# First full hand-synchronised kernel for the two-layer graph network: one blocked sweep over the adjacency, a triangular second sweep, and both layer norms

A Trainium2 kernel in raw Bass, reviewed for correctness before it was run.

## The reference

~~~python
import numpy as np
import jax
import jax.numpy as jnp
def _softmax(x, axis=-1):
    return jax.nn.softmax(x, axis=axis)
def _gelu(x):
    return jax.nn.gelu(x, approximate=True)
def _silu(x):
    return jax.nn.silu(x)
def _sigmoid(x):
    return jax.nn.sigmoid(x)
def _layernorm(x, axis=-1, eps=1e-05):
    m = jnp.mean(x, axis=axis, keepdims=True)
    v = jnp.var(x, axis=axis, keepdims=True)
    return (x - m) / jnp.sqrt(v + eps)
def _scatter_add(tgt, idx, src, axis=0):
    return tgt.at[idx].add(src)
def _segment_sum(src, seg, n):
    return jax.ops.segment_sum(src, seg, n)
kernel_name = 'mk_adj_resnorm_d2_adj_r2_a3da42'
def setup_inputs(seed: int=0):
    np.random.seed(seed)
    _w = jnp.asarray
    def _rec_inputs():
        import jax
        import jax.numpy as jnp
        _gk = jax.random.key(seed)
        x = -9.806e-05 + 1 * jax.random.normal(jax.random.fold_in(_gk, 1), (4096, 64), jnp.float32)
        _a = jax.random.bernoulli(jax.random.fold_in(_gk, 2), 0.00390625, (4096, 4096))
        _a = jnp.logical_or(_a, jnp.swapaxes(_a, -1, -2))
        _a = jnp.logical_or(_a, jnp.eye(4096, dtype=bool))
        _af = _a.astype(jnp.float32)
        _af = _af * jax.random.uniform(jax.random.fold_in(_gk, 3), (4096, 4096), jnp.float32, 0.05, 5.41998)
        adj = _af
        return (x, adj)
    x, adj = _rec_inputs()
    def _L0_gnn_setup():
        import jax, jax.numpy as jnp
        import numpy as np
        N = 4096
        H = 64
        ALPHA = 0.2
        NEG_INF = -9000000000000000.0
        def gru_cell(x, h, w_ih, w_hh, b_ih, b_hh):
            gi = x @ w_ih.T + b_ih
            gh = h @ w_hh.T + b_hh
            ir, iz, inn = jnp.split(gi, 3, axis=1)
            hr, hz, hn = jnp.split(gh, 3, axis=1)
            r = jax.nn.sigmoid(ir + hr)
            z = jax.nn.sigmoid(iz + hz)
            n = jnp.tanh(inn + r * hn)
            return (1.0 - z) * n + z * h
        def gat(h, node_adj, edge_adj, W, a):
            hw = h @ W
            h_plus = (node_adj > 0).astype(hw.dtype) @ hw
            h_minus = (node_adj < 0).astype(hw.dtype) @ hw
            e_plus = jax.nn.leaky_relu(jnp.concatenate([h_plus, h_minus], axis=1) @ a, ALPHA)
            e_minus = jax.nn.leaky_relu(jnp.concatenate([h_minus, h_plus], axis=1) @ a, ALPHA)
            att = jnp.where(edge_adj > 0, e_plus, NEG_INF)
            att = jnp.where(edge_adj < 0, e_minus, att)
            att = jax.nn.softmax(att, axis=1)
            return att * edge_adj @ hw
        key = jax.random.key(seed)
        ks = jax.random.split(key, 12)
        f32 = jnp.float32
        inp = {'h': jax.random.normal(ks[0], (N, H), f32), 'node_adj': jax.random.normal(ks[1], (N, N), f32), 'edge_adj': jax.random.normal(ks[2], (N, N), f32), 'W_gat': jax.random.normal(ks[3], (H, H), f32) * (1.414 * np.sqrt(6.0 / (2 * H))), 'a_gat': jax.random.normal(ks[4], (2 * H, 1), f32) * (1.414 * np.sqrt(6.0 / (2 * H + 1))), 'w_ih_e': jax.random.normal(ks[5], (3 * H, 2 * H), f32) * 0.01, 'w_hh_e': jax.random.normal(ks[6], (3 * H, H), f32) * 0.01, 'b_ih_e': jnp.zeros((3 * H,), f32), 'b_hh_e': jnp.zeros((3 * H,), f32), 'w_ih_n': jax.random.normal(ks[7], (3 * H, H), f32) * 0.01, 'w_hh_n': jax.random.normal(ks[8], (3 * H, H), f32) * 0.01, 'b_ih_n': jnp.zeros((3 * H,), f32), 'b_hh_n': jnp.zeros((3 * H,), f32)}
        return inp
    _L0_gnn_all = _L0_gnn_setup()
    _L0_gnn_in = {k: v for k, v in _L0_gnn_all.items() if k in ('W_gat', 'a_gat', 'w_ih_e', 'w_hh_e', 'b_ih_e', 'b_hh_e', 'w_ih_n', 'w_hh_n', 'b_ih_n', 'b_hh_n')}
    del _L0_gnn_all
    def _L1_gnn_setup():
        import jax, jax.numpy as jnp
        import numpy as np
        N = 5000
        DIM = 64
        F_CONST = 1.0
        B_CONST = 0.1
        R_CONST = 0.01
        key = jax.random.key(seed)
        k1, k2 = jax.random.split(key)
        t = jnp.zeros((1,), dtype=jnp.float32)
        x = jax.random.uniform(k1, (N, DIM), dtype=jnp.float32)
        A = jax.random.uniform(k2, (N, N), dtype=jnp.float32)
        return {'t': t, 'x': x, 'A': A}
    _L1_gnn_all = _L1_gnn_setup()
    _L1_gnn_in = {k: v for k, v in _L1_gnn_all.items() if k in ('t',)}
    del _L1_gnn_all
    return {'x': x, 'adj': adj, 'L0_gnn_W_gat': _L0_gnn_in['W_gat'], 'L0_gnn_a_gat': _L0_gnn_in['a_gat'], 'L0_gnn_w_ih_e': _L0_gnn_in['w_ih_e'], 'L0_gnn_w_hh_e': _L0_gnn_in['w_hh_e'], 'L0_gnn_b_ih_e': _L0_gnn_in['b_ih_e'], 'L0_gnn_b_hh_e': _L0_gnn_in['b_hh_e'], 'L0_gnn_w_ih_n': _L0_gnn_in['w_ih_n'], 'L0_gnn_w_hh_n': _L0_gnn_in['w_hh_n'], 'L0_gnn_b_ih_n': _L0_gnn_in['b_ih_n'], 'L0_gnn_b_hh_n': _L0_gnn_in['b_hh_n'], 'L1_gnn_t': _L1_gnn_in['t']}
def reference(x, adj, L0_gnn_W_gat, L0_gnn_a_gat, L0_gnn_w_ih_e, L0_gnn_w_hh_e, L0_gnn_b_ih_e, L0_gnn_b_hh_e, L0_gnn_w_ih_n, L0_gnn_w_hh_n, L0_gnn_b_ih_n, L0_gnn_b_hh_n, L1_gnn_t):
    import jax
    import jax.numpy as jnp
    def _L0_gnn_ref(h, node_adj, edge_adj, W_gat, a_gat, w_ih_e, w_hh_e, b_ih_e, b_hh_e, w_ih_n, w_hh_n, b_ih_n, b_hh_n):
        import jax, jax.numpy as jnp
        import numpy as np
        N = 4096
        H = 64
        ALPHA = 0.2
        NEG_INF = -9000000000000000.0
        def gru_cell(x, h, w_ih, w_hh, b_ih, b_hh):
            gi = x @ w_ih.T + b_ih
            gh = h @ w_hh.T + b_hh
            ir, iz, inn = jnp.split(gi, 3, axis=1)
            hr, hz, hn = jnp.split(gh, 3, axis=1)
            r = jax.nn.sigmoid(ir + hr)
            z = jax.nn.sigmoid(iz + hz)
            n = jnp.tanh(inn + r * hn)
            return (1.0 - z) * n + z * h
        def gat(h, node_adj, edge_adj, W, a):
            hw = h @ W
            h_plus = (node_adj > 0).astype(hw.dtype) @ hw
            h_minus = (node_adj < 0).astype(hw.dtype) @ hw
            e_plus = jax.nn.leaky_relu(jnp.concatenate([h_plus, h_minus], axis=1) @ a, ALPHA)
            e_minus = jax.nn.leaky_relu(jnp.concatenate([h_minus, h_plus], axis=1) @ a, ALPHA)
            att = jnp.where(edge_adj > 0, e_plus, NEG_INF)
            att = jnp.where(edge_adj < 0, e_minus, att)
            att = jax.nn.softmax(att, axis=1)
            return att * edge_adj @ hw
        d_node = jnp.diag(node_adj)
        d_edge = jnp.diag(edge_adj)
        A_node = node_adj - jnp.diag(d_node)
        A_edge = edge_adj - jnp.diag(d_edge)
        node_support = jnp.concatenate([(A_node > 0).astype(h.dtype) @ h, (A_node < 0).astype(h.dtype) @ h], axis=1)
        edge_output = gru_cell(node_support, h, w_ih_e, w_hh_e, b_ih_e, b_hh_e)
        edge_support = gat(h, A_node, A_edge, W_gat, a_gat)
        node_output = gru_cell(edge_support, h, w_ih_n, w_hh_n, b_ih_n, b_hh_n)
        return d_edge[:, None] * edge_output + d_node[:, None] * node_output
    def _L1_gnn_ref(t, x, A):
        import jax, jax.numpy as jnp
        import numpy as np
        N = 5000
        DIM = 64
        F_CONST = 1.0
        B_CONST = 0.1
        R_CONST = 0.01
        Ax = A @ x
        outer = R_CONST * jnp.sum(x * Ax, axis=1, keepdims=True)
        return F_CONST - B_CONST * x - outer
    x = _layernorm(x + _L0_gnn_ref(x, adj, adj, L0_gnn_W_gat, L0_gnn_a_gat, L0_gnn_w_ih_e, L0_gnn_w_hh_e, L0_gnn_b_ih_e, L0_gnn_b_hh_e, L0_gnn_w_ih_n, L0_gnn_w_hh_n, L0_gnn_b_ih_n, L0_gnn_b_hh_n), axis=-1)
    x = _layernorm(x + _L1_gnn_ref(L1_gnn_t, x, adj), axis=-1)
    return x
_drawn_inputs = setup_inputs
def setup_inputs(seed=0):
    import zlib
    import numpy as np
    out = dict(_drawn_inputs(seed))
    spreads = {'L0_gnn_b_ih_e': (0.0, 0.1),
     'L0_gnn_b_hh_e': (0.0, 0.339),
     'L0_gnn_b_ih_n': (0.0, 0.1),
     'L0_gnn_b_hh_n': (0.0, 0.326)}
    factors = {'L0_gnn_w_hh_e': 3.096, 'L0_gnn_w_hh_n': 3.092}
    for name, (base, spread) in spreads.items():
        noise = np.random.default_rng([zlib.crc32(name.encode()), seed]).standard_normal(out[name].shape)
        drawn = base * np.exp(spread * noise) if base else spread * noise
        out[name] = jnp.asarray(drawn.astype(out[name].dtype))
    for name, factor in factors.items():
        out[name] = (out[name] * factor).astype(out[name].dtype)
    return out
~~~

## The kernel

A first version; none has passed the check yet.

The kernel streams the transposed adjacency through an eight-slot ring and splits each tile into float32r high and low parts. From these, one sweep accumulates the positive-neighbour sums, counts and weighted sums for each 512-row block. A per-block epilogue then runs both GRU cells, the closed-form softmax and the first layer norm. Because new features for earlier blocks are already available, the first sweep also accumulates the part of `A @ x1` below the block diagonal. A second sweep loads only the remaining 36 block pairs, finishing blocks from last to first and writing each through a double-buffered `res`. Negative edges are handled by a branch taken only when a block contains one.

~~~python
import concourse.bass as bass
from concourse import mybir
from contextlib import ExitStack
NEG_INF = -9.0e15
ALPHA = 0.2
EPS = 1e-5
AWAY = 1.0 + 2.0 ** -12
def gnn_ode_kernel(nc: bass.Bass, adj_t, x_rows_d, x_t_d, diag_d, gat_d, w_gat_t_d, w_plus_d,
                   w_minus_d, w_h_d, bias_d, out):
    fp32, f32r, i32 = mybir.dt.float32, mybir.dt.float32r, mybir.dt.int32
    ALU, ACT, AX = mybir.AluOpType, mybir.ActivationFunctionType, mybir.AxisListType
    BLOCKS, UNITS, P, UT, BI = adj_t.shape
    N = BLOCKS * BI
    TILES = N // P
    CH = BI // P
    UPB = UNITS // BLOCKS
    H = 64
    UW = UT * BI
    RAW = 8
    RING = 4
    ctx = ExitStack()
    with ctx:
        def sb(name, shape, dt=fp32):
            return ctx.enter_context(nc.sbuf_tensor(name, shape, dt))
        def sem(name):
            return ctx.enter_context(nc.semaphore(name))
        raw = sb("raw", [P, RAW, UW])
        mask = sb("mask", [P, RING, UW], f32r)
        hi = sb("hi", [P, RING, UW], f32r)
        lo = sb("lo", [P, RING, UW], f32r)
        h_split = sb("h_split", [P, TILES, 2 * H], f32r)
        x1_split = sb("x1_split", [P, TILES, 2 * H], f32r)
        x_rows = sb("x_rows", [P, TILES, H])
        x1_rows = sb("x1_rows", [P, TILES, H])
        ax_part = sb("ax_part", [P, BLOCKS, BI])
        diag = sb("diag", [P, TILES])
        xt_raw = sb("xt_raw", [P, BI])
        xt_hi = sb("xt_hi", [P, BI])
        xt_split = sb("xt_split", [P, BI], f32r)
        ones = sb("ones", [P, P], f32r)
        ident = sb("ident", [P, P])
        pair_ident = sb("pair_ident", [P, H])
        zero_w = sb("zero_w", [P, P], f32r)
        gat = sb("gat", [H, 3 * H + 2])
        w_gat_t = sb("w_gat_t", [H, 2 * H])
        w_plus = sb("w_plus", [P, 3 * H])
        w_minus = sb("w_minus", [P, 3 * H])
        w_value = sb("w_value", [P, 3 * H])
        a_plus = sb("a_plus", [P, 2])
        a_minus = sb("a_minus", [P, 2])
        w_h_raw = sb("w_h_raw", [P, 4 * P])
        w_h_hi = sb("w_h_hi", [P, 4 * P], f32r)
        w_h_lo = sb("w_h_lo", [P, 4 * P], f32r)
        bias_raw = sb("bias_raw", [H, 4 * P])
        bias_split = sb("bias_split", [H, 4 * P], f32r)
        plus_sb = sb("plus_sb", [P, BI])
        value_sb = sb("value_sb", [P, BI])
        count_sb = sb("count_sb", [1, BI])
        minus_sb = sb("minus_sb", [P, BI])
        nvalue_sb = sb("nvalue_sb", [P, BI])
        ncount_sb = sb("ncount_sb", [1, BI])
        gates = sb("gates", [P, CH, 4, P])
        vals = sb("vals", [P, CH, 448])
        above = sb("above", [P, UNITS])
        above_max = sb("above_max", [P, 1])
        above_all = sb("above_all", [1, 1])
        has_minus = sb("has_minus", [1, BLOCKS], i32)
        leaky = sb("leaky", [P, CH, 2])
        absent = sb("absent", [P, CH, 2])
        top = sb("top", [P, CH, 1])
        expo = sb("expo", [P, CH, 3])
        cnt = sb("cnt", [P, CH, 3])
        norm = sb("norm", [P, CH, 1])
        att = sb("att", [P, CH, 3])
        y = sb("y", [P, CH, H])
        sq = sb("sq", [P, CH, H])
        mean = sb("mean", [P, CH, 1])
        var = sb("var", [P, CH, 1])
        rstd = sb("rstd", [P, CH, 1])
        neg_half = sb("neg_half", [P, CH, 1])
        ax_sb = sb("ax_sb", [P, BI])
        res = sb("res", [P, 2, CH, H])
        c_raw = gates[:, 0:1].rearrange("p a b c -> p (a b c)")
        c_mask = sb("c_mask", [P, BI], f32r)
        c_hi = sb("c_hi", [P, BI], f32r)
        c_lo = sb("c_lo", [P, BI], f32r)
        bank = [ctx.enter_context(nc.psum_tensor(f"bank{n}", [P, BI], fp32)) for n in range(8)]
        PLUS, COUNT, VALUE, AX1 = bank[0:4]
        EA, EB = bank[4:6], bank[6:8]
        s_raw = [sem(f"s_raw{n}") for n in range(RAW)]
        s_setup_d = sem("s_setup_d")
        s_const = sem("s_const")
        s_w = sem("s_w")
        s_wsplit = sem("s_wsplit")
        s_tile = sem("s_tile")
        s_mask = sem("s_mask")
        s_hi = sem("s_hi")
        s_lo = sem("s_lo")
        s_free = sem("s_free")
        s_evac = sem("s_evac")
        s_above = sem("s_above")
        s_above_t = sem("s_above_t")
        s_flag = sem("s_flag")
        s_xt_d = sem("s_xt_d")
        s_xt = sem("s_xt")
        s_ep = sem("s_ep")
        s_ep_out = sem("s_ep_out")
        s_expo = sem("s_expo")
        s_exp = sem("s_exp")
        s_gin = sem("s_gin")
        s_act = sem("s_act")
        s_nin = sem("s_nin")
        s_var = sem("s_var")
        s_rstd = sem("s_rstd")
        s_x1 = sem("s_x1")
        s_dve = sem("s_dve")
        s_pool = sem("s_pool")
        c_dma = sem("c_dma")
        c_tile = sem("c_tile")
        c_dve = sem("c_dve")
        c_chain = sem("c_chain")
        c_used = sem("c_used")
        c_out = sem("c_out")
        s_hi2 = sem("s_hi2")
        s_lo2 = sem("s_lo2")
        s_free2 = sem("s_free2")
        s_ax = sem("s_ax")
        s_ax_sb = sem("s_ax_sb")
        s_fin = sem("s_fin")
        s_fin_rd = sem("s_fin_rd")
        s_res = sem("s_res")
        s_out = sem("s_out")
        PAIRS = [(J, I) for J in reversed(range(BLOCKS)) for I in range(J + 1)]
        UNITS2 = [(J, I, h) for J, I in PAIRS for h in range(UPB)]
        LOADS1 = BLOCKS * UNITS
        block = ctx.enter_context(nc.Block())
        def bc(ap, n):
            return ap.to_broadcast([P, CH, n])
        @block.sync
        def _(eng):
            def load(slot, src):
                eng.dma_start(raw[:, slot, :], src.rearrange("p t i -> p (t i)")).then_inc(s_raw[slot], 16)
            eng.dma_start(x_rows[:, :, :], x_rows_d).then_inc(s_setup_d, 16)
            for u in range(RAW):
                load(u, adj_t[0, u, :, :, :])
            with eng.Fori(0, BLOCKS - 1) as I:
                for u in range(UNITS):
                    eng.wait_ge(s_lo, UNITS * I + u + 1)
                    n = u + RAW
                    if n < UNITS:
                        load(n % RAW, adj_t[I, n, :, :, :])
                    else:
                        load(n % RAW, adj_t[I + 1, n - UNITS, :, :, :])
            for u in range(UNITS - RAW):
                eng.wait_ge(s_lo, UNITS * (BLOCKS - 1) + u + 1)
                load(u % RAW, adj_t[BLOCKS - 1, u + RAW, :, :, :])
            for n, (J, I, h) in enumerate(UNITS2):
                if n < RAW:
                    eng.wait_ge(s_lo, LOADS1 - RAW + n + 1)
                else:
                    eng.wait_ge(s_lo2, n - RAW + 1)
                load(n % RAW, adj_t[I, UPB * J + h, :, :, :])
            for n in range(BLOCKS):
                J = BLOCKS - 1 - n
                eng.wait_ge(s_res, n + 1)
                eng.dma_start(out[J * BI:(J + 1) * BI, :].rearrange("(c p) f -> p c f", p=P),
                              res[:, n % 2, :, :]).then_inc(s_out, 16)
            eng.wait_ge(s_out, 16 * BLOCKS)
        @block.gpsimd
        def _(eng):
            eng.memset(ident[:, :], 0.0).then_inc(s_pool, 1)
            eng.memset(pair_ident[:, :], 0.0).then_inc(s_pool, 1)
            eng.memset(neg_half[:, :, :], -0.5).then_inc(s_const, 1)
            eng.wait_ge(s_pool, 2)
            eng.affine_select(out=ident[:, :], in_=ident[:, :], compare_op=ALU.not_equal, fill=1.0,
                              base=0, pattern=[[-1, P]], channel_multiplier=1).then_inc(s_const, 1)
            eng.affine_select(out=pair_ident[:, :], in_=pair_ident[:, :], compare_op=ALU.not_equal,
                              fill=1.0, base=0, pattern=[[-1, H]], channel_multiplier=1).then_inc(s_pool, 1)
            eng.wait_ge(s_pool, 3)
            eng.affine_select(out=pair_ident[:, :], in_=pair_ident[:, :], compare_op=ALU.not_equal,
                              fill=1.0, base=-H, pattern=[[-1, H]], channel_multiplier=1).then_inc(s_const, 1)
            POOL0, POOL_PER = 3, 2
            def zero_diagonal(ap, q, s):
                part = ap[:, q * P:(q + 1) * P]
                eng.affine_select(out=part, in_=part, compare_op=ALU.not_equal, fill=0.0, base=0,
                                  pattern=[[-1, P]], channel_multiplier=1).then_inc(s, 1)
            with eng.Fori(0, BLOCKS) as I:
                for u in range(UNITS):
                    eng.wait_ge(s_raw[u % RAW], 16 * ((UNITS // RAW) * I + u // RAW + 1))
                    with eng.If(I == u // UPB):
                        for t in range(UT):
                            zero_diagonal(raw[:, u % RAW, t * BI:(t + 1) * BI], UT * (u % UPB) + t, s_tile)
                    with eng.Else():
                        eng.sem_inc(s_tile, UT)
                eng.dma_start(xt_raw[:, :], x_t_d[I]).then_inc(s_xt_d, 16)
                eng.wait_ge(s_xt_d, 16 * (I + 1))
                eng.wait_ge(s_ep, CH * I)
                eng.tensor_copy(xt_split[:, :], xt_raw[:, :]).then_inc(s_pool, 1)
                eng.wait_ge(s_pool, POOL_PER * I + POOL0 + 1)
                eng.tensor_copy(xt_hi[H:P, :], xt_split[H:P, :].bitcast(fp32)).then_inc(s_pool, 1)
                eng.wait_ge(s_pool, POOL_PER * I + POOL0 + 2)
                eng.tensor_tensor(xt_split[H:P, :], xt_raw[H:P, :], xt_hi[H:P, :],
                                  ALU.subtract).then_inc(s_xt, 1)
                eng.wait_ge(s_flag, I + 1)
                flag = eng.value_load(has_minus[0:1, bass.ds(I, 1)])
                with eng.If(flag > 0):
                    for J in range(BLOCKS):
                        for q in range(CH):
                            k = CH * J + q
                            eng.wait_ge(c_used, TILES * I + k)
                            eng.dma_start(c_raw, adj_t[I, k // UT, :, k % UT, :]).then_inc(c_dma, 16)
                            eng.wait_ge(c_dma, 16 * (TILES * I + k + 1))
                            with eng.If(I == J):
                                zero_diagonal(c_raw, q, c_tile)
                            with eng.Else():
                                eng.sem_inc(c_tile, 1)
                with eng.Else():
                    eng.sem_inc(c_dma, 16 * TILES)
                    eng.sem_inc(c_tile, TILES)
                eng.wait_ge(s_var, I + 1)
                eng.tensor_tensor(rstd[:, :, :], var[:, :, :], neg_half[:, :, :], ALU.pow).then_inc(s_rstd, 1)
            for n in range(BLOCKS):
                eng.wait_ge(s_var, BLOCKS + n + 1)
                eng.tensor_tensor(rstd[:, :, :], var[:, :, :], neg_half[:, :, :], ALU.pow).then_inc(s_rstd, 1)
        @block.scalar
        def _(eng):
            eng.dma_start(gat[:, :], gat_d).then_inc(s_setup_d, 16)
            eng.dma_start(w_gat_t[:, :], w_gat_t_d).then_inc(s_setup_d, 16)
            eng.dma_start(w_plus[:, :], w_plus_d).then_inc(s_setup_d, 16)
            eng.dma_start(w_minus[:, :], w_minus_d).then_inc(s_setup_d, 16)
            eng.dma_start(w_h_raw[:, :], w_h_d).then_inc(s_setup_d, 16)
            eng.dma_start(bias_raw[:, :], bias_d).then_inc(s_setup_d, 16)
            eng.dma_start(diag[:, :], diag_d).then_inc(s_setup_d, 16)
            eng.wait_ge(s_setup_d, 8 * 16)
            eng.activation(h_split[:, :, 0:H], x_rows[:, :, :], ACT.Copy).then_inc(s_wsplit, 1)
            eng.activation(w_h_hi[:, :], w_h_raw[:, :], ACT.Copy).then_inc(s_wsplit, 1)
            with eng.Fori(0, BLOCKS) as I:
                for u in range(UNITS):
                    g = UNITS * I + u
                    eng.wait_ge(s_tile, UT * (g + 1))
                    eng.wait_ge(s_free, g + 1)
                    eng.activation(hi[:, u % RING, :], raw[:, u % RAW, :], ACT.Copy,
                                   scale=AWAY).then_inc(s_hi, 1)
                eng.wait_ge(s_free, UNITS * (I + 1) + RING)
                eng.activation(plus_sb[:, :], PLUS[:, :], ACT.Copy).then_inc(s_evac, 1)
                eng.activation(ax_part[:, bass.ds(I, 1), :].rearrange("p a i -> p (a i)"), AX1[:, :],
                               ACT.Copy).then_inc(s_evac, 1)
                eng.wait_ge(s_flag, I + 1)
                flag = eng.value_load(has_minus[0:1, bass.ds(I, 1)])
                for c in range(CH):
                    eng.wait_ge(s_ep, CH * I + c + 1)
                    eng.activation(gates[:, c, :, :].rearrange("p g n -> p (g n)"), EA[c % 2][:, :],
                                   ACT.Copy).then_inc(s_ep_out, 1)
                    with eng.If(flag > 0):
                        eng.activation(vals[:, c, :], EB[c % 2][:, 0:448], ACT.Copy).then_inc(s_ep_out, 1)
                    with eng.Else():
                        eng.activation(vals[:, c, 0:195], EB[c % 2][:, 0:195], ACT.Copy).then_inc(s_ep_out, 1)
                eng.wait_ge(s_expo, I + 1)
                eng.activation(expo[:, :, :], expo[:, :, :], ACT.Exp).then_inc(s_exp, 1)
                eng.wait_ge(s_gin, I + 1)
                eng.activation(gates[:, :, 0:2, :], gates[:, :, 0:2, :], ACT.Tanh,
                               scale=0.5).then_inc(s_act, 1)
                eng.wait_ge(s_nin, I + 1)
                eng.activation(gates[:, :, 2, :], gates[:, :, 2, :], ACT.Tanh).then_inc(s_act, 1)
            fin = 0
            for n, (J, I, h) in enumerate(UNITS2):
                eng.wait_ge(s_raw[n % RAW], 16 * (LOADS1 // RAW + n // RAW + 1))
                eng.wait_ge(s_free2, n + 1)
                eng.activation(hi[:, n % RING, :], raw[:, n % RAW, :], ACT.Copy).then_inc(s_hi2, 1)
                if I == J and h == UPB - 1:
                    eng.wait_ge(s_ax, fin + 1)
                    if fin:
                        eng.wait_ge(s_fin, fin)
                    eng.activation(ax_sb[:, :], bank[J][:, :], ACT.Copy).then_inc(s_ax_sb, 1)
                    fin += 1
        @block.vector
        def _(eng):
            eng.wait_ge(s_setup_d, 8 * 16)
            eng.memset(mask[:, 0, 0:P].bitcast(fp32), 1.0).then_inc(s_dve, 1)
            eng.memset(zero_w[:, :].bitcast(fp32), 0.0).then_inc(s_const, 1)
            eng.memset(bias_split[:, :].bitcast(fp32), 0.0).then_inc(s_dve, 1)
            eng.wait_ge(s_dve, 2)
            eng.tensor_copy(ones[:, :], mask[:, 0, 0:P].bitcast(fp32)).then_inc(s_const, 1)
            eng.wait_ge(s_wsplit, 2)
            eng.tensor_tensor(h_split[:, :, H:2 * H], x_rows[:, :, :], h_split[:, :, 0:H].bitcast(fp32),
                              ALU.subtract).then_inc(s_wsplit, 1)
            eng.tensor_tensor(w_h_lo[:, :], w_h_raw[:, :], w_h_hi[:, :].bitcast(fp32),
                              ALU.subtract).then_inc(s_wsplit, 1)
            eng.tensor_copy(bias_split[0:2, :], bias_raw[0:2, :]).then_inc(s_wsplit, 1)
            eng.tensor_copy(bias_split[32:34, :], bias_raw[32:34, :]).then_inc(s_dve, 1)
            eng.wait_ge(s_dve, 3)
            eng.tensor_tensor(bias_split[32:34, :], bias_raw[32:34, :], bias_split[32:34, :].bitcast(fp32),
                              ALU.subtract).then_inc(s_wsplit, 1)
            eng.wait_ge(s_w, 1)
            eng.tensor_copy(w_value[:, :], EA[0][:, 0:3 * H]).then_inc(s_wsplit, 1)
            eng.tensor_copy(a_plus[:, :], EA[0][:, 3 * H:3 * H + 2]).then_inc(s_wsplit, 1)
            eng.tensor_copy(a_minus[:, 0:1], EA[0][:, 3 * H + 1:3 * H + 2]).then_inc(s_wsplit, 1)
            eng.tensor_copy(a_minus[:, 1:2], EA[0][:, 3 * H:3 * H + 1]).then_inc(s_wsplit, 1)
            BASE = 3
            PER_BLOCK = 34
            links = [0]
            def link(ins, at):
                links[0] += 1
                ins.then_inc(s_dve, 1)
                eng.wait_ge(s_dve, at + links[0])
            def layer_norm(at, norm_before):
                link(eng.reduce_sum(mean[:, :, :], y[:, :, :], AX.X), at)
                link(eng.tensor_scalar(mean[:, :, :], mean[:, :, :], 1.0 / H, None, ALU.mult), at)
                link(eng.tensor_tensor(y[:, :, :], y[:, :, :], bc(mean[:, :, :], H), ALU.subtract), at)
                link(eng.tensor_tensor(sq[:, :, :], y[:, :, :], y[:, :, :], ALU.mult), at)
                link(eng.reduce_sum(var[:, :, :], sq[:, :, :], AX.X), at)
                eng.tensor_scalar(var[:, :, :], var[:, :, :], 1.0 / H, EPS, ALU.mult, ALU.add).then_inc(s_var, 1)
                eng.wait_ge(s_rstd, norm_before + 1)
            with eng.Fori(0, BLOCKS) as I:
                for u in range(UNITS):
                    g = UNITS * I + u
                    eng.wait_ge(s_tile, UT * (g + 1))
                    eng.wait_ge(s_free, g + 1)
                    eng.tensor_scalar(mask[:, u % RING, :], raw[:, u % RAW, :], 0.0, None,
                                      ALU.is_gt).then_inc(s_mask, 1)
                    eng.wait_ge(s_hi, g + 1)
                    eng.tensor_tensor_reduce(out=lo[:, u % RING, :], in0=raw[:, u % RAW, :],
                                             in1=hi[:, u % RING, :].bitcast(fp32), scale=1.0, scalar=-3.0e38,
                                             op0=ALU.subtract, op1=ALU.max,
                                             accum_out=above[:, u:u + 1]).then_inc(s_lo, 1)
                at = PER_BLOCK * I + BASE
                links[0] = 0
                eng.wait_ge(s_free, UNITS * (I + 1) + RING)
                eng.tensor_copy(value_sb[:, :], VALUE[:, :]).then_inc(s_evac, 1)
                eng.tensor_copy(count_sb[:, :], COUNT[0:1, :]).then_inc(s_evac, 1)
                eng.wait_ge(s_lo, UNITS * (I + 1))
                eng.reduce_max(above_max[:, :], above[:, :], AX.X).then_inc(s_above, 1)
                eng.wait_ge(s_above_t, I + 1)
                link(eng.reduce_max(above_all[:, :], EB[0][0:1, 0:P], AX.X), at)
                eng.tensor_scalar(has_minus[0:1, bass.ds(I, 1)], above_all[:, :], 0.0, None,
                                  ALU.is_gt).then_inc(s_flag, 1)
                eng.wait_ge(s_flag, I + 1)
                flag = eng.value_load(has_minus[0:1, bass.ds(I, 1)])
                with eng.If(flag > 0):
                    with eng.Fori(0, TILES) as k:
                        n = TILES * I + k
                        eng.wait_ge(c_tile, n + 1)
                        eng.wait_ge(c_used, n)
                        eng.tensor_scalar(c_mask[:, :], c_raw, 0.0, None, ALU.is_lt).then_inc(c_dve, 1)
                        eng.tensor_scalar(c_hi[:, :], c_raw, 0.0, None, ALU.min).then_inc(c_dve, 1)
                        eng.wait_ge(c_dve, 3 * n + 2)
                        eng.scalar_tensor_tensor(c_lo[:, :], c_raw, 0.0, c_hi[:, :].bitcast(fp32),
                                                 ALU.min, ALU.subtract).then_inc(c_dve, 1)
                    eng.wait_ge(c_used, TILES * (I + 1))
                    eng.tensor_copy(minus_sb[:, :], EA[0][:, :]).then_inc(c_out, 1)
                    eng.tensor_copy(ncount_sb[:, :], EA[1][0:1, :]).then_inc(c_out, 1)
                    eng.tensor_copy(nvalue_sb[:, :], EB[1][:, :]).then_inc(c_out, 1)
                with eng.Else():
                    eng.sem_inc(c_dve, 3 * TILES)
                    eng.sem_inc(c_out, 3)
                eng.wait_ge(s_ep_out, 2 * CH * (I + 1))
                link(eng.tensor_copy(cnt[:, :, 0:1], vals[:, :, 194:195]), at)
                with eng.If(flag > 0):
                    eng.tensor_copy(cnt[:, :, 1:2], vals[:, :, 195:196]).then_inc(s_dve, 1)
                with eng.Else():
                    eng.memset(cnt[:, :, 1:2], 0.0).then_inc(s_dve, 1)
                links[0] += 1
                eng.wait_ge(s_dve, at + links[0])
                link(eng.tensor_tensor(cnt[:, :, 2:3], cnt[:, :, 0:1], cnt[:, :, 1:2], ALU.add), at)
                link(eng.tensor_scalar(cnt[:, :, 2:3], cnt[:, :, 2:3], -1.0, float(N), ALU.mult, ALU.add), at)
                link(eng.scalar_tensor_tensor(leaky[:, :, :], vals[:, :, 192:194], ALPHA, vals[:, :, 192:194],
                                              ALU.mult, ALU.max), at)
                link(eng.tensor_scalar(absent[:, :, :], cnt[:, :, 0:2], 0.0, 4 * NEG_INF, ALU.is_le, ALU.mult), at)
                link(eng.tensor_tensor(leaky[:, :, :], leaky[:, :, :], absent[:, :, :], ALU.add), at)
                link(eng.tensor_tensor(top[:, :, :], leaky[:, :, 0:1], leaky[:, :, 1:2], ALU.max), at)
                link(eng.tensor_scalar(top[:, :, :], top[:, :, :], NEG_INF, None, ALU.max), at)
                link(eng.tensor_tensor(expo[:, :, 0:2], leaky[:, :, :], bc(top[:, :, :], 2), ALU.subtract), at)
                eng.tensor_scalar(expo[:, :, 2:3], top[:, :, :], -1.0, NEG_INF, ALU.mult, ALU.add).then_inc(s_expo, 1)
                eng.wait_ge(s_exp, I + 1)
                link(eng.tensor_tensor(cnt[:, :, :], cnt[:, :, :], expo[:, :, :], ALU.mult), at)
                link(eng.reduce_sum(norm[:, :, :], cnt[:, :, :], AX.X), at)
                link(eng.reciprocal(norm[:, :, :], norm[:, :, :]), at)
                link(eng.tensor_tensor(att[:, :, 0:2], expo[:, :, 0:2], bc(norm[:, :, :], 2), ALU.mult), at)
                link(eng.tensor_tensor(att[:, :, 2:3], att[:, :, 1:2], att[:, :, 0:1], ALU.subtract), at)
                for c in range(CH):
                    g3 = gates[:, c, 0:3, H:P]
                    v3 = vals[:, c, 0:3 * H].rearrange("p (g f) -> p g f", g=3)
                    eng.scalar_tensor_tensor(g3, v3, att[:, c, 0:1], g3, ALU.mult, ALU.add).then_inc(s_dve, 1)
                links[0] += CH
                eng.wait_ge(s_dve, at + links[0])
                with eng.If(flag > 0):
                    for c in range(CH):
                        g3 = gates[:, c, 0:3, H:P]
                        v3 = vals[:, c, 256:256 + 3 * H].rearrange("p (g f) -> p g f", g=3)
                        eng.scalar_tensor_tensor(g3, v3, att[:, c, 2:3], g3, ALU.mult, ALU.add).then_inc(c_chain, 1)
                with eng.Else():
                    eng.sem_inc(c_chain, CH)
                eng.wait_ge(c_chain, CH * (I + 1))
                eng.sem_inc(s_gin, 1)
                eng.wait_ge(s_act, 2 * I + 1)
                link(eng.scalar_tensor_tensor(gates[:, :, 3, :], gates[:, :, 0, :], 1.0, gates[:, :, 3, :],
                                              ALU.add, ALU.mult), at)
                eng.scalar_tensor_tensor(gates[:, :, 2, :], gates[:, :, 3, :], 0.5, gates[:, :, 2, :],
                                         ALU.mult, ALU.add).then_inc(s_nin, 1)
                eng.wait_ge(s_act, 2 * I + 2)
                xb = x_rows[:, bass.ds(CH * I, CH), :]
                for net in range(2):
                    eng.tensor_tensor(gates[:, :, 3, net * H:(net + 1) * H], xb,
                                      gates[:, :, 2, net * H:(net + 1) * H], ALU.subtract).then_inc(s_dve, 1)
                links[0] += 2
                eng.wait_ge(s_dve, at + links[0])
                link(eng.scalar_tensor_tensor(gates[:, :, 1, :], gates[:, :, 1, :], 1.0, gates[:, :, 3, :],
                                              ALU.add, ALU.mult), at)
                link(eng.scalar_tensor_tensor(gates[:, :, 2, :], gates[:, :, 1, :], 0.5, gates[:, :, 2, :],
                                              ALU.mult, ALU.add), at)
                link(eng.tensor_tensor(y[:, :, :], gates[:, :, 2, 0:H], gates[:, :, 2, H:P], ALU.add), at)
                link(eng.tensor_tensor(y[:, :, :], y[:, :, :],
                                       diag[:, bass.ds(CH * I, CH)].rearrange("p (c o) -> p c o", o=1).to_broadcast([P, CH, H]),
                                       ALU.mult), at)
                link(eng.tensor_tensor(y[:, :, :], y[:, :, :], xb, ALU.add), at)
                layer_norm(at, I)
                x1b = x1_rows[:, bass.ds(CH * I, CH), :]
                link(eng.tensor_tensor(x1b, y[:, :, :], bc(rstd[:, :, :], H), ALU.mult), at)
                x1h = x1_split[:, bass.ds(CH * I, CH), 0:H]
                eng.tensor_copy(x1h, x1b).then_inc(s_x1, 1)
                eng.wait_ge(s_x1, 2 * I + 1)
                eng.tensor_tensor(x1_split[:, bass.ds(CH * I, CH), H:2 * H], x1b, x1h.bitcast(fp32),
                                  ALU.subtract).then_inc(s_x1, 1)
            assert links[0] == PER_BLOCK, links[0]
            links[0] = 0
            at = BASE + PER_BLOCK * BLOCKS
            def finish(n):
                J = BLOCKS - 1 - n
                x1b = x1_rows[:, CH * J:CH * (J + 1), :]
                eng.wait_ge(s_fin, n + 1)
                axp = bank[BLOCKS - 1][:, 0:CH * H].rearrange("p (c f) -> p c f", c=CH)
                eng.tensor_tensor(sq[:, :, :], axp, x1b, ALU.mult).then_inc(s_fin_rd, 1)
                eng.wait_ge(s_fin_rd, n + 1)
                link(eng.reduce_sum(mean[:, :, :], sq[:, :, :], AX.X), at)
                link(eng.tensor_scalar(mean[:, :, :], mean[:, :, :], 0.01, None, ALU.mult), at)
                link(eng.tensor_scalar(y[:, :, :], x1b, -0.1, 1.0, ALU.mult, ALU.add), at)
                link(eng.tensor_tensor(y[:, :, :], y[:, :, :], bc(mean[:, :, :], H), ALU.subtract), at)
                link(eng.tensor_tensor(y[:, :, :], y[:, :, :], x1b, ALU.add), at)
                layer_norm(at, BLOCKS + n)
                if n >= 2:
                    eng.wait_ge(s_out, 16 * (n - 1))
                eng.tensor_tensor(res[:, n % 2, :, :], y[:, :, :], bc(rstd[:, :, :], H),
                                  ALU.mult).then_inc(s_res, 1)
            fin = 0
            for n, (J, I, h) in enumerate(UNITS2):
                eng.wait_ge(s_hi2, n + 1)
                eng.tensor_tensor(lo[:, n % RING, :], raw[:, n % RAW, :], hi[:, n % RING, :].bitcast(fp32),
                                  ALU.subtract).then_inc(s_lo2, 1)
                if I == J and h == UPB - 1:
                    finish(fin)
                    fin += 1
        @block.tensor
        def _(eng):
            def mm(bank_, w, v, start=False, stop=True):
                return eng.matmul(bank_, w, v, start=start, stop=stop, skip_group_check=True)
            eng.sem_inc(s_free, RING)
            eng.wait_ge(s_setup_d, 8 * 16)
            mm(EA[0][:, 0:3 * H + 2], w_gat_t[:, :], gat[:, :], start=True).then_inc(s_w, 1)
            eng.wait_ge(s_wsplit, 10)
            eng.wait_ge(s_const, 5)
            with eng.Fori(0, BLOCKS) as I:
                for u in range(UNITS):
                    g = UNITS * I + u
                    J = u // UPB
                    s = u % RING
                    if u == 0:
                        eng.wait_ge(s_evac, 4 * I)
                        eng.wait_ge(s_hi, g + 1)
                        mm(AX1[:, :], zero_w[:, :], hi[:, s, 0:BI], start=True)
                    eng.wait_ge(s_mask, g + 1)
                    for t in range(UT):
                        j = UT * u + t
                        v = slice(t * BI, (t + 1) * BI)
                        mm(PLUS[:, :], h_split[:, j, :], mask[:, s, v], start=(j == 0))
                        mm(COUNT[:, :], ones[:, :], mask[:, s, v], start=(j == 0))
                    eng.wait_ge(s_lo, g + 1)
                    if J < BLOCKS - 1:
                        with eng.If(I > J):
                            eng.wait_ge(s_x1, 2 * (J + 1))
                            for t in range(UT):
                                j = UT * u + t
                                v = slice(t * BI, (t + 1) * BI)
                                mm(AX1[:, :], x1_split[:, j, :], hi[:, s, v])
                                mm(AX1[:, :], x1_split[:, j, :], lo[:, s, v])
                    for t in range(UT):
                        j = UT * u + t
                        v = slice(t * BI, (t + 1) * BI)
                        mm(VALUE[:, :], h_split[:, j, :], hi[:, s, v], start=(j == 0))
                        last = mm(VALUE[:, :], h_split[:, j, :], lo[:, s, v])
                    last.then_inc(s_free, 1)
                eng.wait_ge(s_above, I + 1)
                eng.wait_ge(s_ep_out, 2 * CH * I)
                eng.transpose(EB[0][0:1, 0:P], above_max[:, :], ident[:, :]).then_inc(s_above_t, 1)
                eng.wait_ge(s_flag, I + 1)
                flag = eng.value_load(has_minus[0:1, bass.ds(I, 1)])
                with eng.If(flag > 0):
                    for k in range(TILES):
                        eng.wait_ge(c_dve, 3 * (TILES * I + k + 1))
                        mm(EA[0][:, :], h_split[:, k, :], c_mask[:, :], start=(k == 0))
                        mm(EA[1][:, :], ones[:, :], c_mask[:, :], start=(k == 0))
                        mm(EB[1][:, :], h_split[:, k, :], c_hi[:, :], start=(k == 0))
                        mm(EB[1][:, :], h_split[:, k, :], c_lo[:, :]).then_inc(c_used, 1)
                with eng.Else():
                    eng.sem_inc(c_used, TILES)
                eng.wait_ge(c_out, 3 * (I + 1))
                eng.wait_ge(s_evac, 4 * (I + 1))
                eng.wait_ge(s_xt, I + 1)
                for c in range(CH):
                    cs = slice(c * P, (c + 1) * P)
                    A, B = EA[c % 2], EB[c % 2]
                    gate3 = A[:, 0:3 * P].rearrange("p (g n) -> p g n", g=3)[:, :, 0:H]
                    if c >= 2:
                        eng.wait_ge(s_ep_out, 2 * (CH * I + c - 1))
                    mm(A[:, :], ones[0:H, :], bias_split[:, :], start=True)
                    mm(A[:, :], xt_split[:, cs], w_h_hi[:, :])
                    mm(A[:, :], xt_split[:, cs], w_h_lo[:, :])
                    mm(gate3, plus_sb[:, cs], w_plus[:, :].rearrange("p (g f) -> p g f", g=3))
                    with eng.If(flag > 0):
                        mm(gate3, minus_sb[:, cs], w_minus[:, :].rearrange("p (g f) -> p g f", g=3))
                        mm(B[:, 256:256 + 3 * H], nvalue_sb[:, cs], w_value[:, :], start=True)
                        mm(B[:, 195:196], ncount_sb[:, cs], ident[0:1, 0:1], start=True)
                        mm(B[:, 192:194], minus_sb[:, cs], a_minus[:, :], start=True)
                        mm(B[:, 192:194], plus_sb[:, cs], a_plus[:, :])
                    with eng.Else():
                        mm(B[:, 192:194], plus_sb[:, cs], a_plus[:, :], start=True)
                    mm(B[:, 194:195], count_sb[:, cs], ident[0:1, 0:1], start=True)
                    mm(B[:, 0:3 * H], value_sb[:, cs], w_value[:, :], start=True).then_inc(s_ep, 1)
            eng.sem_inc(s_free2, RING)
            eng.wait_ge(s_ep_out, 2 * CH * BLOCKS)
            eng.wait_ge(s_x1, 2 * BLOCKS)
            def finish(n):
                J = BLOCKS - 1 - n
                eng.wait_ge(s_ax_sb, n + 1)
                if n:
                    eng.wait_ge(s_fin_rd, n)
                for c in range(CH):
                    o = bank[BLOCKS - 1][:, c * H:(c + 1) * H]
                    mm(o, ax_part[:, J, c * P:(c + 1) * P], pair_ident[:, :], start=True)
                    last = mm(o, ax_sb[:, c * P:(c + 1) * P], pair_ident[:, :])
                last.then_inc(s_fin, 1)
            fin = 0
            for n, (J, I, h) in enumerate(UNITS2):
                s = n % RING
                eng.wait_ge(s_lo2, n + 1)
                for t in range(UT):
                    j = UT * (UPB * J + h) + t
                    v = slice(t * BI, (t + 1) * BI)
                    mm(bank[I][:, :], x1_split[:, j, :], hi[:, s, v], start=(J == BLOCKS - 1 and h == 0 and t == 0))
                    last = mm(bank[I][:, :], x1_split[:, j, :], lo[:, s, v])
                last.then_inc(s_free2, 1)
                if I == J and h == UPB - 1:
                    eng.wait_ge(s_free2, RING + n + 1)
                    eng.sem_inc(s_ax, 1)
                    finish(fin)
                    fin += 1
def kernel(x, adj, L0_gnn_W_gat, L0_gnn_a_gat, L0_gnn_w_ih_e, L0_gnn_w_hh_e, L0_gnn_b_ih_e,
           L0_gnn_b_hh_e, L0_gnn_w_ih_n, L0_gnn_w_hh_n, L0_gnn_b_ih_n, L0_gnn_b_hh_n, L1_gnn_t):
    import numpy as np
    import concourse.bacc as bacc
    from concourse.bass_utils import run_bass_kernel_spmd as run
    N, H = x.shape
    P, BI, UT = 128, 512, 2
    B = N // BI
    x, adj = np.asarray(x), np.asarray(adj)
    def gates(e, n, parts):
        e3, n3 = (np.asarray(a).T.reshape(-1, 3, H) for a in (e, n))
        full = np.zeros((e3.shape[0], 4, 2, H), np.float32)
        for third, part in enumerate(parts):
            full[:, part, 0] = e3[:, third]
            full[:, part, 1] = n3[:, third]
        return full.reshape(-1, 8 * H)
    w_ih_e = np.asarray(L0_gnn_w_ih_e).T
    w_h = gates(L0_gnn_w_hh_e, L0_gnn_w_hh_n, (0, 1, 3))
    b_hh = gates(np.asarray(L0_gnn_b_hh_e)[:, None], np.asarray(L0_gnn_b_hh_n)[:, None], (0, 1, 3))
    b_ih = gates(np.asarray(L0_gnn_b_ih_e)[:, None], np.asarray(L0_gnn_b_ih_n)[:, None], (0, 1, 2))
    bias = np.zeros((H, 8 * H), np.float32)
    bias[0:2] = bias[32:34] = np.concatenate([b_hh, b_ih])
    a = np.asarray(L0_gnn_a_gat).reshape(2, H).T
    w_gat_t = np.asarray(L0_gnn_W_gat).T
    xt = np.ascontiguousarray(x.T).reshape(H, B, BI).transpose(1, 0, 2)
    arrays = {
        "adj_t": adj.reshape(B, BI, N // (UT * P), UT, P).transpose(0, 2, 4, 3, 1),
        "x_rows_d": x.reshape(N // P, P, H).transpose(1, 0, 2),
        "x_t_d": np.concatenate([xt, xt], axis=1),
        "diag_d": np.diagonal(adj).reshape(N // P, P).T,
        "gat_d": np.concatenate([np.asarray(L0_gnn_w_ih_n).T, a], axis=1),
        "w_gat_t_d": np.concatenate([w_gat_t, w_gat_t], axis=1),
        "w_plus_d": np.concatenate([w_ih_e[:H], w_ih_e[:H]]),
        "w_minus_d": np.concatenate([w_ih_e[H:], w_ih_e[H:]]),
        "w_h_d": np.concatenate([w_h, w_h]),
        "bias_d": bias,
    }
    arrays = {name: np.ascontiguousarray(v) for name, v in arrays.items()}
    nc = bacc.Bacc("TRN2", target_bir_lowering=False, num_devices=1)
    args = [nc.dram_tensor(name, v.shape, mybir.dt.from_np(v.dtype), kind="ExternalInput").ap()
            for name, v in arrays.items()]
    out = nc.dram_tensor("out", (N, H), mybir.dt.float32, kind="ExternalOutput").ap()
    gnn_ode_kernel(nc, *args, out)
    return run(nc, [arrays], core_ids=[0]).results[0]["out"]
~~~

## The check

The check is the build for the chip, then a run in the instruction-level simulator with its race detector on. The run must end, and the outputs must be finite and agree with the reference within bounds. The ways it can end:

A. it passes
B. a data race: two accesses to the same memory (SBUF, PSUM or DRAM) that nothing orders, a PSUM bank conflict among them
C. a semaphore race: a wait that different increments can meet, or an increment or clear that is not ordered with a wait and can change what the wait sees
D. deadlock or hang: instructions wait on each other for ever, whether the build finds the cycle, the simulator stops, or the run times out
E. NaN or inf turns up in an output or on the way
F. wrong values: finite, but they differ from the reference by more than the check allows
G. a read of memory that was never written or still holds another tile's data, or an access out of bounds
H. the build refuses the kernel: no space, an operand or instruction that the hardware rules do not allow, or a check of the builder such as low-precision accumulation
I. the chip stops the program with an error

## The review, before the run

Sizes: BLOCKS=8, UNITS=16, UPB=2, CH=4, TILES=32, RAW=8, RING=4, and 72 entries in `UNITS2`.

**Output path of the second sweep (least trusted).** `res` has two slots. From its third call, the vector engine's `finish(n)` executes `eng.wait_ge(s_out, 16 * (n - 1))`. Only the sync queue increments `s_out`, and its output loop stands after the whole loop of second-sweep loads. Each of those loads from index 8 on waits on `eng.wait_ge(s_lo2, n - RAW + 1)`.

- The J=7 group has 16 units, J=6 has 14 and J=5 has 12, so `finish(2)` comes after unit 41.
- At that point `s_lo2` is 42, and the vector engine waits for `s_out` ≥ 16.
- Sync can issue load 49, which needs 42. Load 50 needs `s_lo2` ≥ 43.
- The 43rd increment belongs to unit 42, which the vector engine reaches only after `finish(2)`.
- The first output DMA needs `s_res` ≥ 1, long since met, but it sits behind loads 50 to 71 in the same in-order stream.

Vector waits for sync and sync waits for vector. No other engine raises `s_out` or `s_lo2`, so no timing avoids the cycle. The scalar and tensor engines then stall as well.

**`s_tile` on gpsimd.** Diagonal units increment it when each `affine_select` completes; other units use `eng.sem_inc(s_tile, UT)`. The Trainium skill's PSUM page says a sequencer instruction follows dispatch of earlier work, not its completion. Unit 2I+2 could therefore add its 2 while the selects of units 2I and 2I+1 are in flight, and satisfy their waits. The code guards this elsewhere by waiting on `c_chain` before `sem_inc(s_gin, 1)`. By estimate the selects finish well before either reader arrives, but a strict detector could object.

**First-sweep ring.** `s_free` starts at 4, and unit g waits for g+1, which is completion of unit g−4. The loads number 8 + 112 + 8 = 128, with one outstanding per `s_raw` slot. A raw slot is reloaded after `s_lo`, which follows both the mask and `s_hi`. Safe.

**PSUM.** `s_evac` gains four per block before banks 0–3 restart. Before `EA` and `EB` are reused across blocks, `wait_ge(s_ep_out, 2 * CH * I)` holds; within a block, c=2 waits for c=0's two copies. Each `start=True` on disjoint columns of one bank follows a finished group. In the second sweep, bank 7 is reused for `finish` after `s_ax_sb`, and later after `s_fin_rd`.

**Counts.** `s_wsplit` reaches 2+4+4=10, `s_const` reaches 5 and `s_setup_d` reaches 128. The per-block vector links total 34, matching the assertion. Every untaken branch supplies its increments.

**Space.** The SBUF tensors sum to about 209,700 bytes per partition, below the about 208 KiB that the skill's SBUF page leaves usable. It is tight but fits. The eight PSUM tensors use one bank each.

**Build rules.** `zero_w` and `bias_split` are zeroed through an fp32 view and then feed float32r matmuls, while `ones` goes through a copy. A producer-dtype check could refuse that. The gpsimd `ALU.pow` is also unconfirmed.

**Numerics and layout.** `hi + lo` recovers `raw`. `AWAY` keeps `lo` ≤ 0 for nonnegative input, so the negative branch is not taken. The absent-edge term gives exponent 0 rather than NaN. Columns of `vals` beyond 195 are not read when the flag is clear. Gate order, the tanh form of sigmoid, diagonal removal in layer one and its retention in layer two match the reference.

Chances: A 2%, B 4%, C 8%, D 74%, E 1%, F 2%, G 1%, H 7%, I 1%.

Forecast: D.

## The result

The version failed with a semaphore race.

~~~text
SemaphoreRace: Activation (I-1161) waits for semaphore $112 s_tile >= 2, which can be met by Pool (I-409) (incremented it to 1), Pool (I-410) (incremented it to 2) and also by Pool (I-428) (incremented it to 6), Pool (I-436) (incremented it to 8), Pool (I-444) (incremented it to 10), Pool (I-452) (incremented it to 12): on hardware the wait may pass after either.
~~~

## The repair

A later version passed the same check. Against the failing version:

~~~diff
--- before.py
+++ after.py
@@ -92,6 +92,7 @@
         s_const = sem("s_const")
         s_w = sem("s_w")
         s_wsplit = sem("s_wsplit")
+        s_diag = sem("s_diag")
         s_tile = sem("s_tile")
         s_mask = sem("s_mask")
         s_hi = sem("s_hi")
@@ -101,6 +102,7 @@
         s_above = sem("s_above")
         s_above_t = sem("s_above_t")
         s_flag = sem("s_flag")
+        s_seen = sem("s_seen")
         s_xt_d = sem("s_xt_d")
         s_xt = sem("s_xt")
         s_ep = sem("s_ep")
@@ -116,6 +118,7 @@
         s_dve = sem("s_dve")
         s_pool = sem("s_pool")
         c_dma = sem("c_dma")
+        c_diag = sem("c_diag")
         c_tile = sem("c_tile")
         c_dve = sem("c_dve")
         c_chain = sem("c_chain")
@@ -129,11 +132,13 @@
         s_fin = sem("s_fin")
         s_fin_rd = sem("s_fin_rd")
         s_res = sem("s_res")
-        s_out = sem("s_out")
+        s_out = [sem(f"s_out{n}") for n in range(2)]
         PAIRS = [(J, I) for J in reversed(range(BLOCKS)) for I in range(J + 1)]
         UNITS2 = [(J, I, h) for J, I in PAIRS for h in range(UPB)]
         LOADS1 = BLOCKS * UNITS
         block = ctx.enter_context(nc.Block())
+        def seen(eng):
+            eng.sem_inc(s_seen, 1)
         def bc(ap, n):
             return ap.to_broadcast([P, CH, n])
         @block.sync
@@ -160,12 +165,6 @@
                 else:
                     eng.wait_ge(s_lo2, n - RAW + 1)
                 load(n % RAW, adj_t[I, UPB * J + h, :, :, :])
-            for n in range(BLOCKS):
-                J = BLOCKS - 1 - n
-                eng.wait_ge(s_res, n + 1)
-                eng.dma_start(out[J * BI:(J + 1) * BI, :].rearrange("(c p) f -> p c f", p=P),
-                              res[:, n % 2, :, :]).then_inc(s_out, 16)
-            eng.wait_ge(s_out, 16 * BLOCKS)
         @block.gpsimd
         def _(eng):
             eng.memset(ident[:, :], 0.0).then_inc(s_pool, 1)
@@ -187,21 +186,25 @@
             with eng.Fori(0, BLOCKS) as I:
                 for u in range(UNITS):
                     eng.wait_ge(s_raw[u % RAW], 16 * ((UNITS // RAW) * I + u // RAW + 1))
+                    seen(eng)
                     with eng.If(I == u // UPB):
                         for t in range(UT):
-                            zero_diagonal(raw[:, u % RAW, t * BI:(t + 1) * BI], UT * (u % UPB) + t, s_tile)
-                    with eng.Else():
-                        eng.sem_inc(s_tile, UT)
+                            zero_diagonal(raw[:, u % RAW, t * BI:(t + 1) * BI], UT * (u % UPB) + t, s_diag)
+                        eng.wait_ge(s_diag, CH * I + UT * (u % UPB + 1))
+                    eng.sem_inc(s_tile, 1)
                 eng.dma_start(xt_raw[:, :], x_t_d[I]).then_inc(s_xt_d, 16)
                 eng.wait_ge(s_xt_d, 16 * (I + 1))
                 eng.wait_ge(s_ep, CH * I)
+                seen(eng)
                 eng.tensor_copy(xt_split[:, :], xt_raw[:, :]).then_inc(s_pool, 1)
                 eng.wait_ge(s_pool, POOL_PER * I + POOL0 + 1)
+                seen(eng)
                 eng.tensor_copy(xt_hi[H:P, :], xt_split[H:P, :].bitcast(fp32)).then_inc(s_pool, 1)
                 eng.wait_ge(s_pool, POOL_PER * I + POOL0 + 2)
                 eng.tensor_tensor(xt_split[H:P, :], xt_raw[H:P, :], xt_hi[H:P, :],
                                   ALU.subtract).then_inc(s_xt, 1)
                 eng.wait_ge(s_flag, I + 1)
+                seen(eng)
                 flag = eng.value_load(has_minus[0:1, bass.ds(I, 1)])
                 with eng.If(flag > 0):
                     for J in range(BLOCKS):
@@ -210,18 +213,26 @@
                             eng.wait_ge(c_used, TILES * I + k)
                             eng.dma_start(c_raw, adj_t[I, k // UT, :, k % UT, :]).then_inc(c_dma, 16)
                             eng.wait_ge(c_dma, 16 * (TILES * I + k + 1))
+                            seen(eng)
                             with eng.If(I == J):
-                                zero_diagonal(c_raw, q, c_tile)
-                            with eng.Else():
-                                eng.sem_inc(c_tile, 1)
+                                zero_diagonal(c_raw, q, c_diag)
+                                eng.wait_ge(c_diag, CH * I + q + 1)
+                            eng.sem_inc(c_tile, 1)
                 with eng.Else():
                     eng.sem_inc(c_dma, 16 * TILES)
                     eng.sem_inc(c_tile, TILES)
+                    eng.sem_inc(c_diag, CH)
                 eng.wait_ge(s_var, I + 1)
                 eng.tensor_tensor(rstd[:, :, :], var[:, :, :], neg_half[:, :, :], ALU.pow).then_inc(s_rstd, 1)
             for n in range(BLOCKS):
+                J = BLOCKS - 1 - n
                 eng.wait_ge(s_var, BLOCKS + n + 1)
                 eng.tensor_tensor(rstd[:, :, :], var[:, :, :], neg_half[:, :, :], ALU.pow).then_inc(s_rstd, 1)
+                eng.wait_ge(s_res, n + 1)
+                eng.dma_start(out[J * BI:(J + 1) * BI, :].rearrange("(c p) f -> p c f", p=P),
+                              res[:, n % 2, :, :]).then_inc(s_out[n % 2], 16)
+            for done in s_out:
+                eng.wait_ge(done, 16 * BLOCKS // 2)
         @block.scalar
         def _(eng):
             eng.dma_start(gat[:, :], gat_d).then_inc(s_setup_d, 16)
@@ -237,7 +248,7 @@
             with eng.Fori(0, BLOCKS) as I:
                 for u in range(UNITS):
                     g = UNITS * I + u
-                    eng.wait_ge(s_tile, UT * (g + 1))
+                    eng.wait_ge(s_tile, g + 1)
                     eng.wait_ge(s_free, g + 1)
                     eng.activation(hi[:, u % RING, :], raw[:, u % RAW, :], ACT.Copy,
                                    scale=AWAY).then_inc(s_hi, 1)
@@ -246,6 +257,7 @@
                 eng.activation(ax_part[:, bass.ds(I, 1), :].rearrange("p a i -> p (a i)"), AX1[:, :],
                                ACT.Copy).then_inc(s_evac, 1)
                 eng.wait_ge(s_flag, I + 1)
+                seen(eng)
                 flag = eng.value_load(has_minus[0:1, bass.ds(I, 1)])
                 for c in range(CH):
                     eng.wait_ge(s_ep, CH * I + c + 1)
@@ -314,11 +326,11 @@
             with eng.Fori(0, BLOCKS) as I:
                 for u in range(UNITS):
                     g = UNITS * I + u
-                    eng.wait_ge(s_tile, UT * (g + 1))
+                    eng.wait_ge(s_tile, g + 1)
                     eng.wait_ge(s_free, g + 1)
+                    eng.wait_ge(s_hi, g + 1)
                     eng.tensor_scalar(mask[:, u % RING, :], raw[:, u % RAW, :], 0.0, None,
                                       ALU.is_gt).then_inc(s_mask, 1)
-                    eng.wait_ge(s_hi, g + 1)
                     eng.tensor_tensor_reduce(out=lo[:, u % RING, :], in0=raw[:, u % RAW, :],
                                              in1=hi[:, u % RING, :].bitcast(fp32), scale=1.0, scalar=-3.0e38,
                                              op0=ALU.subtract, op1=ALU.max,
@@ -335,6 +347,7 @@
                 eng.tensor_scalar(has_minus[0:1, bass.ds(I, 1)], above_all[:, :], 0.0, None,
                                   ALU.is_gt).then_inc(s_flag, 1)
                 eng.wait_ge(s_flag, I + 1)
+                seen(eng)
                 flag = eng.value_load(has_minus[0:1, bass.ds(I, 1)])
                 with eng.If(flag > 0):
                     with eng.Fori(0, TILES) as k:
@@ -355,6 +368,7 @@
                     eng.sem_inc(c_out, 3)
                 eng.wait_ge(s_ep_out, 2 * CH * (I + 1))
                 link(eng.tensor_copy(cnt[:, :, 0:1], vals[:, :, 194:195]), at)
+                seen(eng)
                 with eng.If(flag > 0):
                     eng.tensor_copy(cnt[:, :, 1:2], vals[:, :, 195:196]).then_inc(s_dve, 1)
                 with eng.Else():
@@ -383,6 +397,7 @@
                     eng.scalar_tensor_tensor(g3, v3, att[:, c, 0:1], g3, ALU.mult, ALU.add).then_inc(s_dve, 1)
                 links[0] += CH
                 eng.wait_ge(s_dve, at + links[0])
+                seen(eng)
                 with eng.If(flag > 0):
                     for c in range(CH):
                         g3 = gates[:, c, 0:3, H:P]
@@ -438,7 +453,7 @@
                 link(eng.tensor_tensor(y[:, :, :], y[:, :, :], x1b, ALU.add), at)
                 layer_norm(at, BLOCKS + n)
                 if n >= 2:
-                    eng.wait_ge(s_out, 16 * (n - 1))
+                    eng.wait_ge(s_out[n % 2], 16 * (n // 2))
                 eng.tensor_tensor(res[:, n % 2, :, :], y[:, :, :], bc(rstd[:, :, :], H),
                                   ALU.mult).then_inc(s_res, 1)
             fin = 0
@@ -492,6 +507,7 @@
                 eng.wait_ge(s_ep_out, 2 * CH * I)
                 eng.transpose(EB[0][0:1, 0:P], above_max[:, :], ident[:, :]).then_inc(s_above_t, 1)
                 eng.wait_ge(s_flag, I + 1)
+                seen(eng)
                 flag = eng.value_load(has_minus[0:1, bass.ds(I, 1)])
                 with eng.If(flag > 0):
                     for k in range(TILES):
~~~

## Which parts matter

Each of these was run through the same check:

- only the part of the repair at lines 95 to 119 (from `s_tile = sem("s_tile")`) of the failing version: failed with a semaphore race, as before
- the repair without its part at lines 190 to 216 (from `with eng.If(I == u // UPB):`) of the failing version: failed with a semaphore race, as before
- the repair without its part at lines 220 to 240 (from `eng.wait_ge(s_var, I + 1)`) of the failing version: deadlocked ("DeadlockException: Deadlock detected! / simulate(): machine quiescent with 16 timeline(s) still parked — deadlock: /   core 0 I-1420: parked on SemWait { wait: SyncWait { sync_type: semaphore, id: 113, ant_name: Some("s_tile"), wait_mode: sem_ge_reg, wait_value: None, wait_reg: Some("Activation_tmp_1417") }, receive_overhead_ns: 4 }")
- the repair without its part at lines 249 to 338 (from `flag = eng.value_load(has_minus[0:1, bass.ds(I, 1)])`) of the failing version: deadlocked ("DeadlockException: Deadlock detected! / simulate(): machine quiescent with 14 timeline(s) still parked — deadlock: /   core 0 I-1444: parked on SemWait { wait: SyncWait { sync_type: semaphore, id: 117, ant_name: Some("s_free"), wait_mode: sem_ge_reg, wait_value: None, wait_reg: Some("Activation_tmp_1440") }, receive_overhead_ns: 8 }")

## Why

`s_tile` was raised by two kinds of Pool instruction. For a diagonal unit, the two selects in `zero_diagonal(..., s_tile)` each add 1 when they complete. For any other unit, the branch runs `eng.sem_inc(s_tile, UT)`, which adds 2 and waits for no select.

In block 0, units 0 and 1 are diagonal, because `I == u // UPB`. Unit 0's selects bring the count to 1 and 2, and unit 1's bring it to 3 and 4. Units 2, 3, 4 and 5 then add 2 each, giving 6, 8, 10 and 12. The message lists 1, 2, 6, 8, 10 and 12; unit 1's selects, at 3 and 4, are not in it.

The wait for 2 is `eng.wait_ge(s_tile, UT * (g + 1))` at g = 0 on Activation. The waits on Pool between unit 0's selects and unit 2's increment are only for loads, `s_raw[1]` and `s_raw[2]`, and the first eight loads are issued without conditions. Nothing holds that increment until unit 0's selects complete. It alone takes the count from 0 to 2, so Activation could read `raw` slot 0 before its diagonal is cleared. The vector engine's wait has the same form.

The cure is in three linked places:

- On Pool, selects now raise `s_diag`. The diagonal branch waits for `CH * I + UT * (u % UPB + 1)`, and then `eng.sem_inc(s_tile, 1)` runs for every unit. A block has four selects and CH is 4, so the count holds over all trips. `s_tile` now has one kind of incrementer, in program order, behind the completion wait. This removes the race and does not merely silence the check.
- Activation and the vector engine now wait for `g + 1`.

The runs agree:

- The declarations alone still race, and so does the repair without the Pool part.
- Without lines 220 to 240, Activation still asks for 2(g + 1) while each unit supplies 1. After seven units, 15 loads have been issued, but unit 7 needs 16. That wait precedes the `s_hi` that leads to `s_lo`, and sync needs `s_lo` before it loads further.
- Without lines 249 to 338, the vector engine keeps the old count and stalls the same way. `s_free` then stops at 11, and Activation parks on `s_free`, as printed.

`c_tile` had the same mixture of incrementers, and `c_diag` removes it in the same way. There, though, each tile's `eng.wait_ge(c_used, TILES * I + k)` already follows the previous tile's use, and that use follows its `c_tile` wait, so a later increment could not overtake an earlier select. No run isolates this part.

Moving the output DMAs from sync to Pool has nothing to do with this message. It does break the cycle worked out in the review: load 50 needs `s_lo2` ≥ 43, the vector engine waits for `s_out` after unit 41, and the first store sits behind the loads. That deadlock follows from the code but was not run. The run without lines 220 to 240 lacks the new store loop, yet it stops earlier on `s_tile`. Splitting `s_out` by slot also keeps partial increments of two stores from filling one count; this too is not isolated.

The evidence does not settle what the `seen` lines do, since nothing waits on `s_seen`. Nor does it settle whether moving the `s_hi` wait ahead of the mask matters, or why the tool's list ends at 12.

## On a chip

It could do harm: the Trainium skill's PSUM page says the sequencer waits only for earlier instructions to be dispatched, so the plain increment can land while the selects are in flight. Uncleared diagonal entries could then enter `mask`, `hi` or `lo`, giving wrong sums with no error. Nothing shown measures whether the timing would ever make it happen.

## The review in hindsight

The review named the cause but chose another letter. Its `s_tile` paragraph says that unit 2I+2 could add its 2 "while the selects of units 2I and 2I+1 are in flight, and satisfy their waits", which at I = 0 covers the wait that the tool names, unit 0's.

The step that went wrong is "By estimate the selects finish well before either reader arrives, but a strict detector could object." No estimate is shown, and likely timing is not an order. The check had a race detector on, and the review had already noticed that `s_gin` is guarded by a wait while `s_tile` is not. C received 8%.

It also did not compare when each fault would appear. The `s_tile` wait belongs to the first unit of the first block, while the `s_out` cycle can bite only at `finish(2)` in the second sweep. The check has one ending, and a fault that stops the run early hides a later one, so the earlier defect should have weighed more.

The `s_out` deadlock still follows from the code, and the repair restructures that path, but no run shows it by itself. The review considered `s_out` only for that cycle and did not mention that two stores in flight could share the semaphore.

## What to carry to other kernels

When one branch signals by an instruction's completion and the other by a plain `sem_inc` on the same semaphore, check whether a later plain increment can meet an earlier wait. Wait for the completions on a separate semaphore first, then raise the shared one by the same kind of increment in both cases. Change every consumer's count in the same edit: here a single engine left on the old count deadlocked. When several faults are found, place each on the run's timeline before deciding which one shows first.
